# A change to a kernel

A Trainium2 kernel in raw Bass. Each change is traced through the code before it is run; then its result is given, and at the end why.

## The inputs

From the reference program:

~~~python
kernel_name = 'mk_audio_tower_d1_tok_audfeat256_r4_e2315c'
~~~

The reference program's inputs, by name, type and shape:

~~~text
x: float32 [32, 375, 64]
L0_tok_score_proj: float32 [64, 1]
L0_attn_qkv_w: float32 [192, 64]
L0_attn_qkv_b: float32 [192]
L0_attn_proj_w: float32 [64, 64]
L0_attn_proj_b: float32 [64]
L0_attn_logit_scale: float32 [8]
L0_attn_mlp1_w: float32 [96, 2]
L0_attn_mlp1_b: float32 [96]
L0_attn_mlp2_w: float32 [8, 96]
L0_attn_mlp2_b: float32 [8]
L0_ffn_gamma: float32 [64]
L0_ffn_beta: float32 [64]
L0_ffn_Wr: float32 [64, 8]
L0_ffn_br: float32 [8]
L0_ffn_W1: float32 [8, 64, 128]
L0_ffn_b1: float32 [8, 128]
L0_ffn_W2: float32 [8, 128, 64]
L0_ffn_b2: float32 [8, 64]
~~~

## The kernel

This version passes the check below. Parts that the changes do not touch are left out, as marked.

~~~python
import concourse.bass as bass
from concourse import mybir
from contextlib import ExitStack
B, N, C = 32, 375, 64
NSEL = N // 2
H, D = 8, 8
E, HID = 8, 128
META = 96
HALF = (NSEL + 1) // 2
LQ = 2 * HALF
REST = NSEL - HALF
TP, TC = 125, 3
REL = LQ + NSEL - 1
KSCALE = 16.0
WSCALE = 64.0
QW = 32
NCH, CB = 8, 4
CT = 2 * CB
EPS = 1e-5
MAGIC = float(0x5F3759DF)
class Batch:
    def __init__(self, pair, rest):
        self.pair, self.rest = pair, rest
    def __add__(self, d):
        return Batch(self.pair, self.rest + d)
    @property
    def n(self):
        return 2 * self.pair + self.rest
    @property
    def buf(self):
        return self.rest % 2
    @property
    def turn(self):
        return self.pair + self.rest // 2
    def within(self, count):
        return not isinstance(self.pair, int) or 0 <= self.n < count
def passed(eng, sem, value):
    if not isinstance(value, int) or value > 0:
        eng.wait_ge(sem, value)
def held(eng, sem, value, spare):
    passed(eng, sem, value)
    eng.sem_inc(spare, 1)
def audio_tower(nc, x, score_proj, qkv_w, qkv_b, proj_w, proj_b, logit_scale, mlp1_w, mlp1_b,
                mlp2_w, mlp2_b, gamma, beta, Wr, br, W1, b1, W2, b2, rel_log, out):
    f32, f16, i32 = mybir.dt.float32, mybir.dt.float16, mybir.dt.int32
    ALU, ACT, AX = mybir.AluOpType, mybir.ActivationFunctionType, mybir.AxisListType
    bias_dram = nc.dram_tensor("bias_scratch", (3, H, HALF, REL), f16, kind="Internal").ap()
    ctx = ExitStack()
    with ctx:
        def sb(name, shape, dt=f32):
            return ctx.enter_context(nc.sbuf_tensor(name, shape, dt))
        def ps(name, banks):
            return ctx.enter_context(nc.psum_tensor(name, [128, 512 * banks], f32))
        def sem(name):
            return ctx.enter_context(nc.semaphore(name))
        ident = sb("ident", [128, 128])
        ident16 = sb("ident16", [128, 128], f16)
        before = sb("before", [TP, TC, N])
# ... lines 59 to 82 left out
        X = sb("X", [TP, 2, TC, C + 1])
# ... lines 84 to 94 left out
        qkv = sb("qkv", [HALF, 2, 2, 3 * C])
        sq = sb("sq", [HALF, 2, 2 * C])
        nv = sb("nv", [HALF, 4 * H + 2])
        ni = sb("ni", [HALF, 4 * H + 2], i32)
        ny = sb("ny", [HALF, 4 * H + 2])
        nt = sb("nt", [HALF, 4 * H + 2])
        qk_factor = sb("qk_factor", [HALF, 4 * H])
        qn = sb("qn", [HALF, 2, 2 * C])
        stack = sb("stack", [HALF, 2, 2, 2, H, QW], f16)
        qT1 = sb("qT1", [128, 2, LQ], f16)
        kT = sb("kT", [128, 2, 2, 4, LQ], f16)
        qT2 = sb("qT2", [128, 2, LQ], f16)
        V = sb("V", [128, 2, 2, H, QW])
        P = sb("P", [128, 4, 4, LQ])
        oT = sb("oT", [128, 2, LQ])
        rz = sb("rz", [HALF, 16])
        on = sb("on", [HALF, 2, C])
        onT = sb("onT", [C + 1, LQ])
        hsel = sb("hsel", [HALF, B, 2, C])
# ... lines 114 to 156 left out
        MA = ps("MA", 1)
        MB = ps("MB", 1)
        MA16 = MA[:, :].bitcast(f16)
# ... lines 160 to 166 left out
        S = {n: sem(n) for n in names}
# ... lines 168 to 176 left out
        spare = sem("spare")
        out_done = [out_done0, out_done1]
        x_v = x.rearrange("b (p c) f -> b p c f", c=TC)
        FIRST, LAST = 2, B - 6
        def steps(eng, step):
            for t in range(-5, FIRST):
                step(Batch(0, t))
            with eng.Fori(FIRST // 2, LAST // 2) as k:
                step(Batch(k, 0))
                step(Batch(k, 1))
            for t in range(LAST, B + 1):
                step(Batch(0, t))
        def chunk_steps(eng, step):
            for c in range(-2, 2):
                step(Batch(0, c))
            with eng.Fori(1, (NCH - 2) // 2) as k:
                step(Batch(k, 0))
                step(Batch(k, 1))
            for c in range(NCH - 2, NCH):
                step(Batch(0, c))
        block = ctx.enter_context(nc.Block())
        @block.sync
        def _(sp):
            def load_x(b):
                passed(sp, gathered, b.n - 1)
                sp.dma_start(X[:, b.buf, :, 0:C], x_v[b.n, :, :, :]).then_inc(x_loaded[b.buf], 16)
# ... lines 203 to 205 left out
            for tile in range(2):
# ... lines 207 to 212 left out
                src = bass.AP(bias_dram.tensor, bias_dram.offset + 2 * H * HALF * REL + NSEL - HALF * tile,
                              [[REL - 1, HALF], [HALF * REL, H], [1, NSEL]])
                sp.dma_start(bias_q[0:HALF, tile, :, :], src).then_inc(bias_loaded, 16)
            with sp.Fori(1, B // 2) as k:
                load_x(Batch(k, 0))
                load_x(Batch(k, 1))
            def store(c):
                if not c.within(NCH):
                    return
                sp.wait_ge(y_dve, 24 * (c.n + 1))
                for half, rows in ((0, HALF), (1, REST)):
                    dst = out[bass.ds(c.n * CB, CB), half * HALF:half * HALF + rows, :].rearrange("b p f -> p b f")
                    src = yo[0:rows, c.buf, :, :].rearrange("p (b t) f -> p b t f", t=2)[:, :, half, :]
                    sp.dma_start(dst, src).then_inc(out_done[c.buf], 16)
# ... lines 227 to 230 left out
        def _(pool):
            nc.gpsimd.memset(ident[:, :], 0.0).then_inc(const_pool, 1)
            nc.gpsimd.memset(tiny[:, :], -1e-37).then_inc(const_pool, 1)
            nc.gpsimd.iota(place_i[:, :], pattern=[[1, LQ]], base=0, channel_multiplier=0).then_inc(const_pool, 1)
            nc.gpsimd.iota(prio_i[:, :], pattern=[[-1, E]], base=E, channel_multiplier=0).then_inc(const_pool, 1)
            pool.wait_ge(const_pool, 4)
            nc.gpsimd.affine_select(out=ident[:, :], in_=ident[:, :], compare_op=ALU.not_equal, fill=1.0,
                                    base=0, pattern=[[-1, 128]], channel_multiplier=1).then_inc(const_pool, 1)
# ... lines 239 to 242 left out
            def newton(sems, count, base, y, v, t):
                for r in range(3):
                    nc.gpsimd.tensor_tensor(t, y, y, ALU.mult).then_inc(sems, 1)
                    pool.wait_ge(sems, base + 4 * r + 1)
                    nc.gpsimd.tensor_tensor(t, t, v, ALU.mult).then_inc(sems, 1)
                    held(pool, sems, base + 4 * r + 2, spare)
                    nc.gpsimd.tensor_scalar(t, t, -0.5, 1.5, ALU.mult, ALU.add).then_inc(sems, 1)
                    pool.wait_ge(sems, base + 4 * r + 3)
                    nc.gpsimd.tensor_tensor(y, y, t, ALU.mult).then_inc(sems, 1)
                    if r < 2 or count > 12:
                        pool.wait_ge(sems, base + 4 * r + 4)
            def step(t):
                b = t + 1
                if b.within(B):
                    pool.wait_ge(qkv_out, 2 * (b.n + 1))
                    held(pool, pv_done, 4 * (b.n - 1), spare)
                    for tile in range(2):
                        nc.gpsimd.tensor_copy(V[0:HALF, b.buf, tile, :, 0:D],
                                              qkv[:, b.buf, tile, 2 * C:3 * C].rearrange("p (h d) -> p h d", d=D)
                                              ).then_inc(v_done, 1)
                b = t + 2
                if b.within(B):
                    held(pool, t2_ready, b.n - 1, spare)
                    nc.gpsimd.memset(stack[:, b.buf, :, 0, :, 24:25].rearrange("p t h o -> p t (h o)"),
                                     0.0).then_inc(max_clear, 1)
                turn = t + 3
                if turn.within(B + 1):
                    pool.wait_ge(norm_steps, 5 * (turn.n + 1))
                    newton(newton_done, 13, 13 * turn.n, ny[:, :], nv[:, :], nt[:, :])
                    passed(pool, stack_dve, 3 * turn.n - 5)
                    nc.gpsimd.tensor_tensor(qk_factor[:, :], ny[:, 0:4 * H],
                                            qk_scale[:, :, :, :].rearrange("p t q h -> p (t q h)"),
                                            ALU.mult).then_inc(newton_done, 1)
                b = t + 5
                if b.within(B):
                    pool.wait_ge(rank_done, TC * (b.n + 1))
                    held(pool, gathered, b.n - 1, spare)
                    for c in range(TC):
                        nc.gpsimd.tensor_scalar(onehot[:, b.buf, c, :], place[:, :], rank[:, b.buf, c:c + 1],
                                                None, ALU.is_equal).then_inc(onehot_done, 1)
            pool.wait_ge(const_dve, CONST_DVE)
            pool.wait_ge(const_act, CONST_ACT)
            steps(pool, step)
            def bc(v):
                return v.rearrange("p (t o) -> p t o", o=1).broadcast_to([HALF, CT, C])
            def rows(v):
                return v.rearrange("p (o f) -> p o f", o=1).broadcast_to([HALF, CT, C])
            def chunk(c):
# ... lines 291 to 295 left out
                for again in range(2):
                    pool.wait_ge(n_stat, 38 * b.n + 19 * (again + 1))
                    newton(n_pool, 13, at + 14 * again, n_y[:, :], n_v[:, :], n_t[:, :])
                    src = h4 if again == 0 else n_x[:, :, :]
                    nc.gpsimd.tensor_tensor(n_z[:, :, :], src, bc(n_mv[:, :, 0]), ALU.subtract).then_inc(n_pool, 1)
                    pool.wait_ge(n_pool, at + 14 * again + 13)
                    if again == 0:
                        nc.gpsimd.tensor_tensor(n_x[:, :, :], n_z[:, :, :], bc(n_y[:, :]), ALU.mult).then_inc(n_pool, 1)
                        pool.wait_ge(n_pool, at + 14)
                    else:
                        nc.gpsimd.tensor_tensor(n_z[:, :, :], n_z[:, :, :], bc(n_y[:, :]), ALU.mult).then_inc(n_pool, 1)
                        pool.wait_ge(n_pool, at + 28)
                nc.gpsimd.tensor_tensor(n_z[:, :, :], n_z[:, :, :], rows(gam[:, :]), ALU.mult).then_inc(n_pool, 1)
                pool.wait_ge(n_pool, at + 29)
                passed(pool, n_hi, b.n)
                nc.gpsimd.tensor_tensor(n_x[:, :, :], n_z[:, :, :], rows(bet[:, :]), ALU.add).then_inc(n_pool, 1)
                pool.wait_ge(n_pool, at + 30)
                pool.wait_ge(n_hi, b.n + 1)
                nc.gpsimd.tensor_tensor(xs[:, :, C:2 * C], n_x[:, :, :], xs[:, :, 0:C],
                                        ALU.subtract).then_inc(n_pool, 1)
            pool.wait_ge(h_done, B)
            chunk_steps(pool, chunk)
        @block.scalar
        def _(act):
# ... lines 320 to 335 left out
            act.wait_ge(const_pe, 5)
            nc.scalar.activation(w_qkv[0:C, 0:META], MA[0:C, 0:META], ACT.Copy).then_inc(const_act, 1)
            nc.scalar.activation(w_qkv[0:C, META:2 * META], MA[0:C, META:2 * META], ACT.Copy).then_inc(const_act, 1)
            nc.scalar.activation(w_proj[0:C, :], MA[0:C, 192:192 + C], ACT.Copy).then_inc(const_act, 1)
            act.wait_ge(const_dve, 1)
            for half in range(2):
# ... lines 342 to 359 left out
            act.dma_start(bias_dram.rearrange("r h p w -> p (r h) w"),
                          dist16.rearrange("p r h w -> p (r h) w")).then_inc(bias_stored, 16)
            def exps(b, u):
                if not b.within(B):
                    return
                g, tile = u // 2, u % 2
                rows = HALF - tile
                act.wait_ge(s2_ready, 4 * b.n + u + 1)
                passed(act, pv_done, 4 * (b.n - 1) + u + 1)
                sv = s2[0:rows, 1024 * (u % 2):1024 * (u % 2) + 1024].rearrange("p (k c) -> p k c", k=2)[:, :, 0:2 * LQ]
                nc.scalar.activation(P[0:rows, u, :, :].rearrange("p (k j) l -> p k (j l)", k=2), sv, ACT.Exp,
                                     scale=1.0 / KSCALE).then_inc(exp_done, 1)
            def step(t):
                b = t
                if b.within(B):
                    act.wait_ge(t2_ready, b.n + 1)
                    passed(act, s2_ready, 4 * b.n)
                    nc.scalar.activation(qT2[:, :, :], MA16[:, 0:2 * LQ].rearrange("p (g l) -> p g l", g=2),
                                         ACT.Copy).then_inc(t2_out, 1)
                b = t + 1
                if b.within(B):
                    act.wait_ge(t1_ready, b.n + 1)
                    passed(act, s1_ready, 8 * b.n)
                    nc.scalar.activation(qT1[:, :, :], MA16[:, 0:2 * LQ].rearrange("p (g l) -> p g l", g=2),
                                         ACT.Copy).then_inc(t1_out, 1)
                    passed(act, s2_ready, 4 * (b.n - 1))
                    for hh in range(4):
                        q = slice(32 * hh, 32 * hh + 32)
                        nc.scalar.activation(kT[q, b.buf, :, hh, :],
                                             MA16[q, 2 * LQ:4 * LQ].rearrange("p (g l) -> p g l", g=2),
                                             ACT.Copy).then_inc(t1_out, 1)
                b = t + (-1)
                if b.within(B):
                    act.wait_ge(pv_done, 4 * (b.n + 1))
                    passed(act, to_ready, b.n)
                    nc.scalar.activation(oT[:, :, :], MB[:, 0:2 * LQ].rearrange("p (g l) -> p g l", g=2),
                                         ACT.Copy).then_inc(oT_out, 1)
                exps(t, 0)
                b = t + 4
                if b.within(B):
                    act.wait_ge(gathered, b.n + 1)
                    passed(act, gate_steps, 7 * b.n)
                    nc.scalar.activation(sel[:, :, :], MA[0:HALF, 0:2 * (C + 1)].rearrange("p (t f) -> p t f", t=2),
                                         ACT.Copy).then_inc(sel_out, 1)
                    act.wait_ge(sel_out, 2 * b.n + 1)
                    nc.scalar.activation(egate[:, :], sel[:, :, C], ACT.Exp, scale=-1.0).then_inc(sel_out, 1)
                exps(t, 1)
                b = t + (-1)
                if b.within(B):
                    act.wait_ge(onT_ready, b.n + 1)
                    passed(act, pr_ready, b.n)
                    nc.scalar.activation(onT[0:C, :], MB[0:C, 0:LQ], ACT.Copy).then_inc(onT_out, 1)
                b = t + 3
                if b.within(B):
                    act.wait_ge(xnT_ready, b.n + 1)
                    passed(act, qkv_ready, b.n)
                    nc.scalar.activation(xnT[0:C, :], MA[0:C, 0:LQ], ACT.Copy).then_inc(xnT_out, 1)
                exps(t, 2)
                b = t + 2
                if b.within(B):
                    act.wait_ge(stack_dve, 3 * b.n + 1)
                    passed(act, t2_ready, b.n - 1)
                    nc.scalar.activation(stack[:, b.buf, :, :, :, 0:D].rearrange("p t q h d -> p (t q h) d"),
                                         qn[:, :, :].rearrange("p t (g d) -> p (t g) d", d=D),
                                         ACT.Copy).then_inc(stack_hi, 1)
                    for qk, at in ((0, D), (1, 2 * D)):
                        nc.scalar.activation(stack[:, b.buf, :, qk, :, at:at + D],
                                             qn[:, :, qk * C:(qk + 1) * C].rearrange("p t (h d) -> p t h d", d=D),
                                             ACT.Copy).then_inc(stack_hi, 1)
                b = t + 3
                if b.within(B):
                    act.wait_ge(qkv_ready, b.n + 1)
                    passed(act, v_done, 2 * (b.n - 1))
                    passed(act, stack_dve, 3 * (b.n - 2) + 1)
                    pv = MA[0:HALF, 0:6 * C].rearrange("p (t f) -> p t f", t=2)
                    nc.scalar.activation(qkv[:, b.buf, :, :], pv, ACT.Copy).then_inc(qkv_out, 1)
                    passed(act, norm_steps, 5 * b.n + 1)
                    nc.scalar.activation(sq[:, :, :], pv[:, :, 0:2 * C], ACT.Square).then_inc(qkv_out, 1)
                exps(t, 3)
            steps(act, step)
            act.wait_ge(const_pe, 22)
            nc.scalar.activation(b1c[:, :], MB[:, 0:E], ACT.Copy).then_inc(const_act, 1)
            act.wait_ge(const_act, CONST_ACT + 1)
            def chunk(c):
                b = c + 2
                layer = c + 1
                for e in range(E):
# ... lines 447 to 453 left out
                    if e == 5 and b.within(NCH):
                        act.wait_ge(n_pool, 31 * b.n + 30)
                        passed(act, xsT_ready, b.n)
                        nc.scalar.activation(xs[:, :, 0:C], n_x[:, :, :], ACT.Copy).then_inc(n_hi, 1)
                if b.within(NCH):
                    act.wait_ge(xsT_ready, b.n + 1)
                    passed(act, h_ready, E * (b.n - 1))
                    passed(act, lg_ready, b.n - 1)
                    nc.scalar.activation(xsT[:, b.buf, :], MA16[:, 0:CT * HALF], ACT.Copy).then_inc(xsT_out, 1)
                    act.wait_ge(gates, 16 * b.n + 13)
                    nc.scalar.activation(th[:, :], dif[:, :], ACT.Tanh, scale=0.5).then_inc(th_done, 1)
            chunk_steps(act, chunk)
        @block.vector
        def _(dve):
# ... lines 468 to 498 left out
            def split_max(b, n):
                if not b.within(B):
                    return
                half, j = n // 4, n % 4
                dve.wait_ge(s1_ready, 8 * b.n + n + 1)
                nc.vector.tensor_reduce(stack[:, b.buf, half, 0, 2 * j:2 * j + 2, 24:25],
                                        s1[0:HALF, 512 * (n % 2):512 * (n % 2) + 2 * NSEL].rearrange("p (h m) -> p h m", h=2),
                                        AX.X, ALU.max, negate=True).then_inc(neg_max, 1)
            def step(t):
# ... lines 508 to 553 left out
                if last.within(B):
                    dve.wait_ge(on_done, 2 * last.n + 1)
                    nc.vector.tensor_tensor(on[:, :, :].rearrange("p t (g d) -> p (t g) d", d=D), to[:, :, 0:D],
                                            rz[:, :].rearrange("p (g o) -> p g o", o=1).broadcast_to([HALF, 16, D]),
                                            ALU.mult).then_inc(on_done, 1)
                if gated.within(B):
                    dve.wait_ge(gate_steps, k + 2)
# ... lines 561 to 575 left out
                if normed.within(B):
# ... lines 577 to 579 left out
                    nc.vector.tensor_tensor(qn[:, :, :].rearrange("p t (g d) -> p t g d", d=D),
                                            qkv[:, b.buf, :, 0:2 * C].rearrange("p t (g d) -> p t g d", d=D),
                                            qk_factor[:, :].rearrange("p (t g o) -> p t g o", t=2, o=1).broadcast_to([HALF, 2, 2 * H, D]),
                                            ALU.mult).then_inc(stack_dve, 1)
                if scored.within(B):
                    b = scored
                    dve.wait_ge(ranks_row, b.n + 1)
                    passed(dve, onehot_done, TC * (b.n - 1))
                    passed(dve, rank_done, TC * b.n)
                    for c in range(TC):
                        nc.vector.scalar_tensor_tensor(flags[:, c, :], MA[0:TP, 0:N], X[:, b.buf, c, C:C + 1],
                                                       before[:, c, :], ALU.subtract, ALU.is_gt,
                                                       accum_out=rank[:, b.buf, c:c + 1]).then_inc(rank_done, 1)
                split_max(t + 1, 4)
                if gated.within(B):
                    b, k = gated, 7 * gated.n
                    held(dve, gate_steps, k + 3, spare)
                    for half in range(2):
                        nc.vector.bn_stats(stats[:, half, :], hsel[:, bass.ds(b.n, 1), half, :].rearrange("p o f -> p (o f)")
                                           ).then_inc(gate_steps, 1)
# ... lines 600 to 604 left out
                if normed.within(B):
                    b = normed
                    dve.wait_ge(stack_hi, 3 * b.n + 1)
                    for qk, at in ((0, 2 * D), (1, D)):
                        nc.vector.tensor_tensor(stack[:, b.buf, :, qk, :, at:at + D],
                                                qn[:, :, qk * C:(qk + 1) * C].rearrange("p t (h d) -> p t h d", d=D),
                                                stack[:, b.buf, :, qk, :, 0:D], ALU.subtract).then_inc(stack_dve, 1)
                split_max(t + 1, 6)
                if last.within(B):
                    dve.wait_ge(pr_ready, last.n + 1)
                    hb = hsel[:, bass.ds(last.n, 1), :, :].rearrange("p o t f -> p (o t f)")
                    nc.vector.tensor_tensor(hb, hb, MB[0:HALF, 0:2 * C], ALU.add).then_inc(h_done, 1)
                split_max(t + 1, 7)
            dve.wait_ge(c_wscore, 16)
            steps(dve, step)
            dve.wait_ge(c_moe, 160)
            nc.vector.tensor_scalar(w1raw[:, :, :], w1raw[:, :, :], WSCALE, None, ALU.mult)
            nc.vector.tensor_scalar(wr_raw[:, :], wr_raw[:, :], WSCALE, None, ALU.mult).then_inc(const_dve, 1)
# ... lines 623 to 629 left out
            nc.vector.tensor_tensor(b2hl[:, 1, :], b2raw[:, :], b2hl[:, 0, :], ALU.subtract).then_inc(const_dve, 1)
            dve.wait_ge(h_done, B)
            def guess(b, again):
                k = 38 * b.n + 19 * again
# ... lines 634 to 640 left out
                dve.wait_ge(n_stat, k + 16)
                nc.vector.tensor_scalar(n_v[:, :], n_mv[:, :, 1], EPS, None, ALU.add).then_inc(n_stat, 1)
                dve.wait_ge(n_stat, k + 17)
                nc.vector.tensor_scalar(n_i[:, :], n_v[:, :].bitcast(i32), 1, None,
                                        ALU.logical_shift_right).then_inc(n_stat, 1)
                dve.wait_ge(n_stat, k + 18)
                nc.vector.tensor_scalar(n_y[:, :].bitcast(i32), n_i[:, :], -1.0, MAGIC, ALU.mult,
                                        ALU.add).then_inc(n_stat, 1)
            def combine(c, j):
                if not c.within(NCH):
# ... lines 651 to 665 left out
            def b8(v):
                return v.rearrange("p (t o) -> p t o", o=1).broadcast_to([HALF, CT, E])
            def over_e(v):
                return v.rearrange("p (o e) -> p o e", o=1).broadcast_to([HALF, CT, E])
            def chunk(c):
# ... lines 671 to 683 left out
                if b.within(NCH):
# ... lines 685 to 709 left out
                    nc.vector.tensor_scalar(wa[:, :], th[:, :], 0.5, 0.5, ALU.mult, ALU.add)
                    nc.vector.tensor_scalar(wb[:, :], th[:, :], -0.5, 0.5, ALU.mult, ALU.add).then_inc(gates, 1)
                    dve.wait_ge(gates, k + 1)
                    nc.vector.tensor_tensor(oh1[:, :, :], oh1[:, :, :], b8(wa[:, :]), ALU.mult)
                    nc.vector.tensor_tensor(oh2[:, :, :], oh2[:, :, :], b8(wb[:, :]), ALU.mult).then_inc(gates, 1)
                    dve.wait_ge(gates, k + 2)
                    nc.vector.tensor_tensor(wfull[:, b.buf, :, :], oh1[:, :, :], oh2[:, :, :], ALU.add).then_inc(gates, 1)
            chunk_steps(dve, chunk)
        @block.tensor
        def _(pe):
# ... lines 720 to 728 left out
            for r in range(2):
                nc.tensor.transpose(MA[0:C, r * META:(r + 1) * META], w_raw[:, r, :], ident[0:META, 0:META]).then_inc(const_pe, 1)
            nc.tensor.transpose(MA[0:C, 192:192 + C], wp_raw[:, :], ident[0:C, 0:C]).then_inc(const_pe, 1)
            pe.wait_ge(const_act, 2)
            pe.wait_ge(const_dve, 2)
# ... lines 734 to 739 left out
            def row_max(b, n):
                if not b.within(B):
                    return
                half, j = n // 4, n % 4
                g, hh = j // 2, 2 * (j % 2)
                if n < 2:
                    pe.wait_ge(t1_out, 5 * b.n + 3 + 2 * n)
                passed(pe, neg_max, 8 * b.n + n - 1)
                o = s1[0:HALF, 512 * (n % 2):512 * (n % 2) + 2 * NSEL]
                mm(o, ident16[:, 0:HALF], bias_q[:, half, 2 * j:2 * j + 2, :].rearrange("p h m -> p (h m)"),
                   start=True, stop=False)
                mm(o.rearrange("p (h m) -> p h m", h=2), qT1[:, g, half * HALF:(half + 1) * HALF],
                   kT[:, b.buf, g, hh:hh + 2, 0:NSEL], start=False, stop=True).then_inc(s1_ready, 1)
            def logits(b, u):
                if not b.within(B):
                    return
                g, tile = u // 2, u % 2
                rows = HALF - tile
                if u == 0:
                    pe.wait_ge(t2_out, b.n + 1)
                passed(pe, exp_done, 4 * b.n + u - 1)
                for k in range(2):
                    at = 1024 * (u % 2) + 512 * k
                    h0 = 4 * g + 2 * k
                    o = s2[0:rows, at:at + 2 * LQ]
                    for part in range(2):
                        mm(o, ident16[:, 0:rows], bias_k[:, tile, part, h0:h0 + 2, :].rearrange("p h l -> p (h l)"),
                           start=part == 0, stop=part == 1)
                    for j in range(2):
                        last = mm(s2[0:rows, at + j * LQ:at + (j + 1) * LQ],
                                  kT[:, b.buf, g, 2 * k + j, tile * HALF:tile * HALF + rows], qT2[:, g, :],
                                  start=False, stop=True, skip_group_check=True)
                last.then_inc(s2_ready, 1)
            def weigh(b, u):
                if not b.within(B):
                    return
                g, tile = u // 2, u % 2
                pe.wait_ge(exp_done, 4 * b.n + u + 1)
                if u == 0:
                    pe.wait_ge(v_done, 2 * (b.n + 1))
                    passed(pe, h_done, b.n)
                for hh in range(4):
                    last = mm(MB[32 * hh:32 * hh + QW, g * LQ:(g + 1) * LQ], V[:, b.buf, tile, 4 * g + hh, :],
                              P[:, u, hh, :], start=tile == 0, stop=tile == 1, tile_position=(0, 32 * hh),
                              skip_group_check=True)
                last.then_inc(pv_done, 1)
            def step(t):
                b = t
                if b.within(B):
                    pe.wait_ge(neg_max, 8 * (b.n + 1))
                    if (t + 2).within(B):
                        pe.wait_ge(qkv_out, 2 * (t.n + 3))
                    for g in range(2):
                        for half in range(2):
                            last = nc.tensor.transpose(MA16[:, g * LQ + half * HALF:g * LQ + (half + 1) * HALF],
                                                       stack[:, b.buf, half, 0, 4 * g:4 * g + 4, :].rearrange("p h w -> p (h w)"),
                                                       ident16[0:HALF, 0:HALF])
                    last.then_inc(t2_ready, 1)
                weigh(t + (-1), 3)
                b = t + 1
                if b.within(B):
                    pe.wait_ge(stack_dve, 3 * (b.n + 1))
                    pe.wait_ge(stack_hi, 3 * (b.n + 1))
                    pe.wait_ge(max_clear, b.n + 1)
                    if (t + 2).within(B):
                        pe.wait_ge(qkv_out, 2 * (t.n + 3))
                    passed(pe, t2_out, b.n)
                    for qk in range(2):
                        for g in range(2):
                            for half in range(2):
                                at = (2 * qk + g) * LQ + half * HALF
                                last = nc.tensor.transpose(MA16[:, at:at + HALF],
                                                           stack[:, b.buf, half, qk, 4 * g:4 * g + 4, :].rearrange("p h w -> p (h w)"),
                                                           ident16[0:HALF, 0:HALF])
                    last.then_inc(t1_ready, 1)
                logits(t, 0)
                row_max(t + 1, 0)
                row_max(t + 1, 1)
                b = t + 4
                if b.within(B):
                    pe.wait_ge(onehot_done, TC * (b.n + 1))
                    if (t + 1).within(B):
                        pe.wait_ge(t1_out, 5 * (t.n + 2))
                    elif (t + 2).within(B):
                        pe.wait_ge(qkv_out, 2 * (t.n + 3))
                    for half in range(2):
                        for c in range(TC):
                            last = mm(MA[0:HALF, half * (C + 1):(half + 1) * (C + 1)],
                                      onehot[:, b.buf, c, half * HALF:(half + 1) * HALF], X[:, b.buf, c, :],
                                      start=c == 0, stop=c == TC - 1)
                    last.then_inc(gathered, 1)
                b = t + (-1)
                if b.within(B):
                    pe.wait_ge(oT_out, b.n + 1)
                    for half in range(2):
                        for g in range(2):
                            last = nc.tensor.transpose(MB[0:HALF, (2 * half + g) * 128:(2 * half + g + 1) * 128],
                                                       oT[:, g, half * HALF:(half + 1) * HALF], ident[:, :])
                    last.then_inc(to_ready, 1)
                logits(t, 1)
                row_max(t + 1, 2)
                b = t + 5
                if b.within(B):
                    pe.wait_ge(score, 2 * (b.n + 1))
                    passed(pe, sel_out, 2 * b.n - 1)
                    for c in range(TC):
                        last = nc.tensor.transpose(MA[0:TP, c * TP:(c + 1) * TP],
                                                   X[:, b.buf, c, C:C + 1].broadcast_to([TP, TP]), ident[0:TP, 0:TP])
                    last.then_inc(ranks_row, 1)
                row_max(t + 1, 3)
                b = t + (-1)
                if b.within(B):
                    held(pe, on_done, 2 * (b.n + 1), spare)
                    for half in range(2):
                        last = nc.tensor.transpose(MB[0:C, half * HALF:(half + 1) * HALF], on[:, half, :],
                                                   ident[0:HALF, 0:HALF])
                    last.then_inc(onT_ready, 1)
                row_max(t + 1, 4)
                logits(t, 2)
                if b.within(B):
                    pe.wait_ge(onT_out, b.n + 1)
                    for half in range(2):
                        last = mm(MB[0:HALF, half * C:(half + 1) * C], onT[:, half * HALF:(half + 1) * HALF], w_proj[:, :],
                                  start=True, stop=True)
                    last.then_inc(pr_ready, 1)
                b = t + 3
                if b.within(B):
                    if (t + 5).within(B):
                        pe.wait_ge(rank_done, TC * (t.n + 6))
                    elif (t + 4).within(B):
                        pe.wait_ge(sel_out, 2 * (t.n + 4) + 1)
                    held(pe, xn_done, 2 * (b.n + 1), spare)
                    for half in range(2):
                        last = nc.tensor.transpose(MA[0:C, half * HALF:(half + 1) * HALF], xn[:, half, :],
                                                   ident[0:HALF, 0:HALF])
                    last.then_inc(xnT_ready, 1)
                row_max(t + 1, 5)
                row_max(t + 1, 6)
                weigh(t, 0)
                if b.within(B):
                    pe.wait_ge(xnT_out, b.n + 1)
                    for half in range(2):
                        last = mm(MA[0:HALF, half * 3 * C:(half + 1) * 3 * C], xnT[:, half * HALF:(half + 1) * HALF],
                                  w_qkv[:, :], start=True, stop=True)
                    last.then_inc(qkv_ready, 1)
                row_max(t + 1, 7)
                weigh(t, 1)
                logits(t, 3)
                weigh(t, 2)
            pe.wait_ge(const_act, CONST_ACT)
            pe.wait_ge(const_dve, CONST_DVE)
            pe.wait_ge(c_qkvb, 16)
            pe.wait_ge(c_projb, 16)
            pe.wait_ge(bias_loaded, 16 * 6)
            steps(pe, step)
            pe.wait_ge(c_moe, 160)
            pe.wait_ge(h_done, B)
            nc.tensor.transpose(MB[:, 0:E], b1raw[:, :], ident[0:E, 0:E]).then_inc(const_pe, 1)
            pe.wait_ge(const_dve, CONST_DVE + 3)
            def first(c, e):
                if not c.within(NCH):
                    return
                if e == 0:
                    pe.wait_ge(xsT_out, c.n + 1)
                passed(pe, gelu_done, E * c.n + e - 1)
                for k in range(2):
                    at = 1024 * (e % 2) + 512 * k
                    for part in range(2):
                        last = mm(s2[:, at:at + 376], w1s[:, e, part, :], xsT[:, c.buf, 376 * k:376 * (k + 1)],
                                  start=part == 0, stop=part == 1)
                last.then_inc(h_ready, 1)
# ... lines 911 to 942 left out
CONST_DVE = 7
CONST_ACT = 7 + 2 * H
_INS = ["x", "L0_tok_score_proj", "L0_attn_qkv_w", "L0_attn_qkv_b", "L0_attn_proj_w", "L0_attn_proj_b",
# ... lines 946 to 948 left out
def kernel(**inputs):
# ... lines 950 to 957 left out
    for name in _INS:
        a = np.ascontiguousarray(inputs[name])
        arrays[f"in_{name}_dram"] = a
        args.append(nc.dram_tensor(f"in_{name}_dram", a.shape, mybir.dt.from_np(a.dtype), kind="ExternalInput").ap())
    arrays["rel_log_dram"] = rel_log
    args.append(nc.dram_tensor("rel_log_dram", rel_log.shape, mybir.dt.float32, kind="ExternalInput").ap())
    args.append(nc.dram_tensor("out_dram", (B, NSEL, C), mybir.dt.float32, kind="ExternalOutput").ap())
# ... lines 965 to 968 left out
~~~

## The check

Each version is built for the chip and then run in the instruction-level simulator with its race detector on. The run must end, and the outputs must be finite and agree with the reference within bounds. A version can fail by a data race, a semaphore race, a deadlock, NaN or inf, wrong values, a read of memory that it has not written, or a refusal by the build. The simulator fills memory that was never written with NaN and refuses most reads of bytes that still belong to an earlier tile.

## Change 1, to the kernel above

~~~diff
--- before.py
+++ after.py
@@ -101,7 +101,7 @@
         qk_factor = sb("qk_factor", [HALF, 4 * H])
         qn = sb("qn", [HALF, 2, 2 * C])
         stack = sb("stack", [HALF, 2, 2, 2, H, QW], f16)
-        qT1 = sb("qT1", [128, 2, LQ], f16)
+        qT1 = sb("qT1", [128, 2, 2, LQ], f16)
         kT = sb("kT", [128, 2, 2, 4, LQ], f16)
         qT2 = sb("qT2", [128, 2, LQ], f16)
         V = sb("V", [128, 2, 2, H, QW])
@@ -252,14 +252,6 @@
                     if r < 2 or count > 12:
                         pool.wait_ge(sems, base + 4 * r + 4)
             def step(t):
-                b = t + 1
-                if b.within(B):
-                    pool.wait_ge(qkv_out, 2 * (b.n + 1))
-                    held(pool, pv_done, 4 * (b.n - 1), spare)
-                    for tile in range(2):
-                        nc.gpsimd.tensor_copy(V[0:HALF, b.buf, tile, :, 0:D],
-                                              qkv[:, b.buf, tile, 2 * C:3 * C].rearrange("p (h d) -> p h d", d=D)
-                                              ).then_inc(v_done, 1)
                 b = t + 2
                 if b.within(B):
                     held(pool, t2_ready, b.n - 1, spare)
@@ -273,6 +265,14 @@
                     nc.gpsimd.tensor_tensor(qk_factor[:, :], ny[:, 0:4 * H],
                                             qk_scale[:, :, :, :].rearrange("p t q h -> p (t q h)"),
                                             ALU.mult).then_inc(newton_done, 1)
+                b = t + 1
+                if b.within(B):
+                    pool.wait_ge(qkv_out, 2 * (b.n + 1))
+                    held(pool, pv_done, 4 * (b.n - 1), spare)
+                    for tile in range(2):
+                        nc.gpsimd.tensor_copy(V[0:HALF, b.buf, tile, :, 0:D],
+                                              qkv[:, b.buf, tile, 2 * C:3 * C].rearrange("p (h d) -> p h d", d=D)
+                                              ).then_inc(v_done, 1)
                 b = t + 5
                 if b.within(B):
                     pool.wait_ge(rank_done, TC * (b.n + 1))
@@ -370,30 +370,18 @@
                 nc.scalar.activation(P[0:rows, u, :, :].rearrange("p (k j) l -> p k (j l)", k=2), sv, ACT.Exp,
                                      scale=1.0 / KSCALE).then_inc(exp_done, 1)
             def step(t):
+                b = t + (-1)
+                if b.within(B):
+                    act.wait_ge(pv_done, 4 * (b.n + 1))
+                    passed(act, to_ready, b.n)
+                    nc.scalar.activation(oT[:, :, :], MB[:, 0:2 * LQ].rearrange("p (g l) -> p g l", g=2),
+                                         ACT.Copy).then_inc(oT_out, 1)
                 b = t
                 if b.within(B):
                     act.wait_ge(t2_ready, b.n + 1)
                     passed(act, s2_ready, 4 * b.n)
                     nc.scalar.activation(qT2[:, :, :], MA16[:, 0:2 * LQ].rearrange("p (g l) -> p g l", g=2),
                                          ACT.Copy).then_inc(t2_out, 1)
-                b = t + 1
-                if b.within(B):
-                    act.wait_ge(t1_ready, b.n + 1)
-                    passed(act, s1_ready, 8 * b.n)
-                    nc.scalar.activation(qT1[:, :, :], MA16[:, 0:2 * LQ].rearrange("p (g l) -> p g l", g=2),
-                                         ACT.Copy).then_inc(t1_out, 1)
-                    passed(act, s2_ready, 4 * (b.n - 1))
-                    for hh in range(4):
-                        q = slice(32 * hh, 32 * hh + 32)
-                        nc.scalar.activation(kT[q, b.buf, :, hh, :],
-                                             MA16[q, 2 * LQ:4 * LQ].rearrange("p (g l) -> p g l", g=2),
-                                             ACT.Copy).then_inc(t1_out, 1)
-                b = t + (-1)
-                if b.within(B):
-                    act.wait_ge(pv_done, 4 * (b.n + 1))
-                    passed(act, to_ready, b.n)
-                    nc.scalar.activation(oT[:, :, :], MB[:, 0:2 * LQ].rearrange("p (g l) -> p g l", g=2),
-                                         ACT.Copy).then_inc(oT_out, 1)
                 exps(t, 0)
                 b = t + 4
                 if b.within(B):
@@ -414,7 +402,6 @@
                     act.wait_ge(xnT_ready, b.n + 1)
                     passed(act, qkv_ready, b.n)
                     nc.scalar.activation(xnT[0:C, :], MA[0:C, 0:LQ], ACT.Copy).then_inc(xnT_out, 1)
-                exps(t, 2)
                 b = t + 2
                 if b.within(B):
                     act.wait_ge(stack_dve, 3 * b.n + 1)
@@ -426,6 +413,7 @@
                         nc.scalar.activation(stack[:, b.buf, :, qk, :, at:at + D],
                                              qn[:, :, qk * C:(qk + 1) * C].rearrange("p t (h d) -> p t h d", d=D),
                                              ACT.Copy).then_inc(stack_hi, 1)
+                exps(t, 2)
                 b = t + 3
                 if b.within(B):
                     act.wait_ge(qkv_ready, b.n + 1)
@@ -436,6 +424,18 @@
                     passed(act, norm_steps, 5 * b.n + 1)
                     nc.scalar.activation(sq[:, :, :], pv[:, :, 0:2 * C], ACT.Square).then_inc(qkv_out, 1)
                 exps(t, 3)
+                b = t + 2
+                if b.within(B):
+                    act.wait_ge(t1_ready, b.n + 1)
+                    passed(act, s1_ready, 8 * (b.n - 1))
+                    nc.scalar.activation(qT1[:, b.buf, :, :], MA16[:, 0:2 * LQ].rearrange("p (g l) -> p g l", g=2),
+                                         ACT.Copy).then_inc(t1_out, 1)
+                    passed(act, s2_ready, 4 * (b.n - 1))
+                    for hh in range(4):
+                        q = slice(32 * hh, 32 * hh + 32)
+                        nc.scalar.activation(kT[q, b.buf, :, hh, :],
+                                             MA16[q, 2 * LQ:4 * LQ].rearrange("p (g l) -> p g l", g=2),
+                                             ACT.Copy).then_inc(t1_out, 1)
             steps(act, step)
             act.wait_ge(const_pe, 22)
             nc.scalar.activation(b1c[:, :], MB[:, 0:E], ACT.Copy).then_inc(const_act, 1)
@@ -590,6 +590,10 @@
                         nc.vector.scalar_tensor_tensor(flags[:, c, :], MA[0:TP, 0:N], X[:, b.buf, c, C:C + 1],
                                                        before[:, c, :], ALU.subtract, ALU.is_gt,
                                                        accum_out=rank[:, b.buf, c:c + 1]).then_inc(rank_done, 1)
+                if last.within(B):
+                    dve.wait_ge(pr_ready, last.n + 1)
+                    hb = hsel[:, bass.ds(last.n, 1), :, :].rearrange("p o t f -> p (o t f)")
+                    nc.vector.tensor_tensor(hb, hb, MB[0:HALF, 0:2 * C], ALU.add).then_inc(h_done, 1)
                 split_max(t + 1, 4)
                 if gated.within(B):
                     b, k = gated, 7 * gated.n
@@ -610,10 +614,6 @@
                                                 qn[:, :, qk * C:(qk + 1) * C].rearrange("p t (h d) -> p t h d", d=D),
                                                 stack[:, b.buf, :, qk, :, 0:D], ALU.subtract).then_inc(stack_dve, 1)
                 split_max(t + 1, 6)
-                if last.within(B):
-                    dve.wait_ge(pr_ready, last.n + 1)
-                    hb = hsel[:, bass.ds(last.n, 1), :, :].rearrange("p o t f -> p (o t f)")
-                    nc.vector.tensor_tensor(hb, hb, MB[0:HALF, 0:2 * C], ALU.add).then_inc(h_done, 1)
                 split_max(t + 1, 7)
             dve.wait_ge(c_wscore, 16)
             steps(dve, step)
@@ -748,7 +748,7 @@
                 o = s1[0:HALF, 512 * (n % 2):512 * (n % 2) + 2 * NSEL]
                 mm(o, ident16[:, 0:HALF], bias_q[:, half, 2 * j:2 * j + 2, :].rearrange("p h m -> p (h m)"),
                    start=True, stop=False)
-                mm(o.rearrange("p (h m) -> p h m", h=2), qT1[:, g, half * HALF:(half + 1) * HALF],
+                mm(o.rearrange("p (h m) -> p h m", h=2), qT1[:, b.buf, g, half * HALF:(half + 1) * HALF],
                    kT[:, b.buf, g, hh:hh + 2, 0:NSEL], start=False, stop=True).then_inc(s1_ready, 1)
             def logits(b, u):
                 if not b.within(B):
@@ -784,41 +784,38 @@
                               skip_group_check=True)
                 last.then_inc(pv_done, 1)
             def step(t):
+                weigh(t + (-1), 3)
+                row_max(t + 1, 0)
                 b = t
                 if b.within(B):
                     pe.wait_ge(neg_max, 8 * (b.n + 1))
-                    if (t + 2).within(B):
-                        pe.wait_ge(qkv_out, 2 * (t.n + 3))
+                    if (t + 1).within(B):
+                        pe.wait_ge(t1_out, 5 * (t.n + 2))
+                    else:
+                        pe.wait_ge(t2_out, t.n)
                     for g in range(2):
                         for half in range(2):
                             last = nc.tensor.transpose(MA16[:, g * LQ + half * HALF:g * LQ + (half + 1) * HALF],
                                                        stack[:, b.buf, half, 0, 4 * g:4 * g + 4, :].rearrange("p h w -> p (h w)"),
                                                        ident16[0:HALF, 0:HALF])
                     last.then_inc(t2_ready, 1)
-                weigh(t + (-1), 3)
-                b = t + 1
-                if b.within(B):
-                    pe.wait_ge(stack_dve, 3 * (b.n + 1))
-                    pe.wait_ge(stack_hi, 3 * (b.n + 1))
-                    pe.wait_ge(max_clear, b.n + 1)
-                    if (t + 2).within(B):
-                        pe.wait_ge(qkv_out, 2 * (t.n + 3))
-                    passed(pe, t2_out, b.n)
-                    for qk in range(2):
+                row_max(t + 1, 1)
+                b = t + (-1)
+                if b.within(B):
+                    pe.wait_ge(oT_out, b.n + 1)
+                    for half in range(2):
                         for g in range(2):
-                            for half in range(2):
-                                at = (2 * qk + g) * LQ + half * HALF
-                                last = nc.tensor.transpose(MA16[:, at:at + HALF],
-                                                           stack[:, b.buf, half, qk, 4 * g:4 * g + 4, :].rearrange("p h w -> p (h w)"),
-                                                           ident16[0:HALF, 0:HALF])
-                    last.then_inc(t1_ready, 1)
+                            last = nc.tensor.transpose(MB[0:HALF, (2 * half + g) * 128:(2 * half + g + 1) * 128],
+                                                       oT[:, g, half * HALF:(half + 1) * HALF], ident[:, :])
+                    last.then_inc(to_ready, 1)
                 logits(t, 0)
-                row_max(t + 1, 0)
-                row_max(t + 1, 1)
+                row_max(t + 1, 2)
                 b = t + 4
                 if b.within(B):
                     pe.wait_ge(onehot_done, TC * (b.n + 1))
-                    if (t + 1).within(B):
+                    if t.within(B):
+                        pe.wait_ge(t2_out, t.n + 1)
+                    elif (t + 1).within(B):
                         pe.wait_ge(t1_out, 5 * (t.n + 2))
                     elif (t + 2).within(B):
                         pe.wait_ge(qkv_out, 2 * (t.n + 3))
@@ -830,14 +827,13 @@
                     last.then_inc(gathered, 1)
                 b = t + (-1)
                 if b.within(B):
-                    pe.wait_ge(oT_out, b.n + 1)
+                    held(pe, on_done, 2 * (b.n + 1), spare)
                     for half in range(2):
-                        for g in range(2):
-                            last = nc.tensor.transpose(MB[0:HALF, (2 * half + g) * 128:(2 * half + g + 1) * 128],
-                                                       oT[:, g, half * HALF:(half + 1) * HALF], ident[:, :])
-                    last.then_inc(to_ready, 1)
+                        last = nc.tensor.transpose(MB[0:C, half * HALF:(half + 1) * HALF], on[:, half, :],
+                                                   ident[0:HALF, 0:HALF])
+                    last.then_inc(onT_ready, 1)
                 logits(t, 1)
-                row_max(t + 1, 2)
+                row_max(t + 1, 3)
                 b = t + 5
                 if b.within(B):
                     pe.wait_ge(score, 2 * (b.n + 1))
@@ -846,45 +842,57 @@
                         last = nc.tensor.transpose(MA[0:TP, c * TP:(c + 1) * TP],
                                                    X[:, b.buf, c, C:C + 1].broadcast_to([TP, TP]), ident[0:TP, 0:TP])
                     last.then_inc(ranks_row, 1)
-                row_max(t + 1, 3)
                 b = t + (-1)
-                if b.within(B):
-                    held(pe, on_done, 2 * (b.n + 1), spare)
-                    for half in range(2):
-                        last = nc.tensor.transpose(MB[0:C, half * HALF:(half + 1) * HALF], on[:, half, :],
-                                                   ident[0:HALF, 0:HALF])
-                    last.then_inc(onT_ready, 1)
-                row_max(t + 1, 4)
-                logits(t, 2)
                 if b.within(B):
                     pe.wait_ge(onT_out, b.n + 1)
                     for half in range(2):
                         last = mm(MB[0:HALF, half * C:(half + 1) * C], onT[:, half * HALF:(half + 1) * HALF], w_proj[:, :],
                                   start=True, stop=True)
                     last.then_inc(pr_ready, 1)
+                row_max(t + 1, 4)
+                logits(t, 2)
+                row_max(t + 1, 5)
                 b = t + 3
                 if b.within(B):
                     if (t + 5).within(B):
                         pe.wait_ge(rank_done, TC * (t.n + 6))
                     elif (t + 4).within(B):
                         pe.wait_ge(sel_out, 2 * (t.n + 4) + 1)
+                    else:
+                        pe.wait_ge(t2_out, t.n + 1)
                     held(pe, xn_done, 2 * (b.n + 1), spare)
                     for half in range(2):
                         last = nc.tensor.transpose(MA[0:C, half * HALF:(half + 1) * HALF], xn[:, half, :],
                                                    ident[0:HALF, 0:HALF])
                     last.then_inc(xnT_ready, 1)
-                row_max(t + 1, 5)
-                row_max(t + 1, 6)
                 weigh(t, 0)
+                logits(t, 3)
                 if b.within(B):
                     pe.wait_ge(xnT_out, b.n + 1)
                     for half in range(2):
                         last = mm(MA[0:HALF, half * 3 * C:(half + 1) * 3 * C], xnT[:, half * HALF:(half + 1) * HALF],
                                   w_qkv[:, :], start=True, stop=True)
                     last.then_inc(qkv_ready, 1)
+                row_max(t + 1, 6)
+                weigh(t, 1)
                 row_max(t + 1, 7)
-                weigh(t, 1)
-                logits(t, 3)
+                b = t + 2
+                if b.within(B):
+                    pe.wait_ge(stack_dve, 3 * (b.n + 1))
+                    pe.wait_ge(stack_hi, 3 * (b.n + 1))
+                    pe.wait_ge(max_clear, b.n + 1)
+                    if (t + 3).within(B):
+                        pe.wait_ge(qkv_out, 2 * (t.n + 4))
+                    else:
+                        pe.wait_ge(t2_out, t.n + 1)
+                    for qk in range(2):
+                        for g in range(2):
+                            for half in range(2):
+                                at = (2 * qk + g) * LQ + half * HALF
+                                last = nc.tensor.transpose(MA16[:, at:at + HALF],
+                                                           stack[:, b.buf, half, qk, 4 * g:4 * g + 4, :].rearrange("p h w -> p (h w)"),
+                                                           ident16[0:HALF, 0:HALF])
+                    last.then_inc(t1_ready, 1)
                 weigh(t, 2)
             pe.wait_ge(const_act, CONST_ACT)
             pe.wait_ge(const_dve, CONST_DVE)
~~~

### Trace

1. Hunks in order.
- `qT1` grows to `[128, 2, 2, LQ]` f16, indexed by `b.buf`.
- Pool: the V copy (batch t+1) moves behind the memset of `stack` and the newton block.
- ACT: the oT copy moves to the front. The T1 copy moves to the end, for batch t+2 instead of t+1, with `s1_ready` threshold `8 * (b.n - 1)`. `exps(t, 2)` moves behind the stack_hi copies.
- DVE: the `h_done` add moves ahead of `split_max(t + 1, 4)`.
- PE: `row_max` reads `qT1[:, b.buf, ...]`. The step is reordered, with T1 at the end for batch t+2 and new waits on MA before T2, gather, xnT and T1.

2. qT1 and kT reuse. ACT writes `qT1[:, b.buf, :, :]` for b=t+2, and that slot's last reader is batch t. `passed(act, s1_ready, 8 * (b.n - 1))` gives 8(t+1), so all eight row_max of batch t are complete. kT has the same slot readers plus logits of batch t; `s2_ready, 4 * (b.n - 1)` = 4(t+1) covers them. For b=0 and b=1 neither wait is needed. At b=2: s1_ready 8, s2_ready 4. At b=31: 240 and 120. The first read is row_max(b,0), which waits 5b+3 (qT1, kT heads 0 and 1), while n=1 waits 5b+5. The slot is closed both ways. Growth is 752 bytes per partition, and both output and input are three-dimensional.

3. MA, the shared bank, on PE in a middle step t=10. T2(10) waits `t1_out` 60, so batch 11's five copies are out. Gather(14) waits `t2_out` 11. Rank(15) waits `sel_out` 29, batch 14's sel copy. xnT(13) waits `rank_done` 48, batch 15. The qkv matmul waits `xnT_out` 14. T1(12) waits `qkv_out` 28, both reads of batch 13. T2(11) then waits `t1_out` 65, batch 12. Every MA writer follows its predecessor's last reader.

4. MA in the prologue. t=-4: gather(0) waits only onehot_done 3, but Pool makes those after `rank_done` 3. t=-3: gather(1) follows onehot_done 6 similarly; qkv(0) is last. t=-2: gather(2) takes the third branch, `qkv_out` 2, batch 0. T1(0) waits `qkv_out` 4, batch 1. t=-1: gather(3) waits `t1_out` 5, batch 0; T1(1) waits 6. t=0: T2(0) waits `t1_out` 10.

5. MA in the epilogue. t=27: gather(31) waits t2_out 28, and xnT(30) waits `sel_out` 63. t=28: no gather or rank, so xnT(31) takes the new else, `t2_out` 29; T1(30) waits qkv_out 64. t=29: T1(31) takes the else, t2_out 30. t=30: T2 waits t1_out 160. t=31: T2 waits t2_out 31, the copy of batch 30. No hole at the ends. The Fori covers t=2 to 25, where t+5 ≤ 30, so `within` being true for a symbolic pair picks the right branches.

6. The stack tile. Could T1(t+2) or its fills meet T2(t), same slot? ACT stack_hi waits `t2_ready` t+1, and Pool's memset is held on the same. DVE's low parts follow stack_hi. T1 waits stack_dve, stack_hi and max_clear for b+1. split_max writes column 24 only after s1_ready of the same batch, which follows its T1. T2 waits `neg_max` 8(t+1). Ordered.

7. MB. Order is weigh(t-1,3), oT copy, `to` transposes after `oT_out` t, then onT transposes after on_done 2t. The onT copy follows, then pr after `onT_out`, the DVE add after pr_ready, and weigh(t,0) after `h_done` t. Since weigh(t,0) now precedes row_max 6, would the old DVE place behind `split_max(t + 1, 6)` have blocked? It would, and the add moved ahead of split_max 4 removes that cycle. The add needs pr, which PE issues before row_max 4; on PE before it stand row_max 3 (neg_max 8b+2) and rank (sel_out), neither behind the add.

8. s1 and s2. row_max(t+1,0), now ahead of T2(t), waits neg_max 8t+7, which is split_max 6 of batch t, the last user of that bank. logits(t,3), now ahead of the qkv matmul, waits exp_done 4t+2, meaning exps 0 and 1. Those precede exps 2 on ACT, so no cycle arises with ACT's later wait on `qkv_ready`.

9. ACT against PE for a cycle. oT at the front waits pv_done 4t, met by weigh(t-1,3), PE's first item, whose exp is in ACT's prior step. qT2 waits T2(t), whose t1_out came at the end of ACT step t-1. exps 0 needs logits 0, which needs oT_out and t2_out. sel needs gather, then exps 1 needs logits 1 behind onT's transposes. Then ACT takes onT, xnT and stack_hi. stack_hi waits stack_dve 3(t+2)+1; the printed qn multiply sits before scored on DVE. exps 2 needs logits 2, issued before xnT. qkv needs xnT_out, already given. exps 3 needs logits 3. The T1 copy needs T1, which needs qkv_out, given. weigh(t,1) needs exps 1 and weigh(t,2), after T1, exps 2. No cycle.

10. Pool. The V copy behind newton: does newton need it? Newton waits norm_steps 5(t+4) from DVE. ACT's wait on `v_done` 2(t+2) sits at qkv(t+3), after xnT(t+3), which already needs newton(t+3). PE weigh(t,0) wants v_done 2(t+1), from Pool step t-1. V's slot is freed by `pv_done` 4t, PE's first item. Square's wait, norm_steps 5(t+3)+1, falls in the same DVE step before newton. Closed.

11. DVE against PE. PE now issues the onT transposes, held on `on_done` 2t, before row_max 3 instead of after it. If DVE had `split_max(t + 1, 3)` ahead of the printed on multiply, a cycle would form. The places of split_max 0 to 3 are left out (partly left out: step). Splits 0, 1 and 2 may stand anywhere ahead, because row_max 0, 1 and 2 precede onT on PE. `to_ready` now comes earlier than before, and gather also precedes onT, so a sel_out wait ahead of the multiply is safe. The printed lines show no cycle; split 3 has room in the omitted stretch between the multiply and scored.

12. row_max 5 precedes xnT and needs only split 3. row_max 7 needs split 5, and T1 needs stack_dve 3(t+3), printed ahead of split 6, so DVE does not need T1 for it. stack_hi(t+2) reaches ACT before exps 2, matching.

13. Weighing. The riskiest new access is T1(t+2) into MA at the end of the step, closed by `qkv_out` 2(t+4), and the qT1 slot, closed by `8 * (b.n - 1)`. The only remaining doubt is the unprinted place of split_max 3, which could turn into a deadlock. All printed counts fit at both ends, so the forecast is a pass.

Verdict before the run: it passes the check (chance of passing: 84 in 100).

### Result

The version passed the check.

## Why change 1 passed

A near version deadlocked:

~~~text
DeadlockException: Deadlock detected!
simulate(): machine quiescent with 43 timeline(s) still parked — deadlock:
  core 0 I-1512: parked on SemWait { wait: SyncWait { sync_type: semaphore, id: 126, ant_name: Some("qkv_ready"), wait_mode: sem_ge_imm, wait_value: Some(5), wait_reg: None }, receive_overhead_ns: 4 }
  core 0 I-2494: parked on SemWait { wait: SyncWait { sync_type: semaphore, id: 136, ant_name: Some("s1_ready"), wait_mode: sem_ge_imm, wait_value: Some(23), wait_reg: None }, receive_overhead_ns: 7 }
[cut]
~~~

From that version to this one:

~~~diff
--- before.py
+++ after.py
@@ -591,4 +591,8 @@
                                                        before[:, c, :], ALU.subtract, ALU.is_gt,
                                                        accum_out=rank[:, b.buf, c:c + 1]).then_inc(rank_done, 1)
+                if last.within(B):
+                    dve.wait_ge(pr_ready, last.n + 1)
+                    hb = hsel[:, bass.ds(last.n, 1), :, :].rearrange("p o t f -> p (o t f)")
+                    nc.vector.tensor_tensor(hb, hb, MB[0:HALF, 0:2 * C], ALU.add).then_inc(h_done, 1)
                 split_max(t + 1, 4)
                 if gated.within(B):
@@ -611,8 +615,4 @@
                                                 stack[:, b.buf, :, qk, :, 0:D], ALU.subtract).then_inc(stack_dve, 1)
                 split_max(t + 1, 6)
-                if last.within(B):
-                    dve.wait_ge(pr_ready, last.n + 1)
-                    hb = hsel[:, bass.ds(last.n, 1), :, :].rearrange("p o t f -> p (o t f)")
-                    nc.vector.tensor_tensor(hb, hb, MB[0:HALF, 0:2 * C], ALU.add).then_inc(h_done, 1)
                 split_max(t + 1, 7)
             dve.wait_ge(c_wscore, 16)
~~~

The weak point is the `h_done` ring between PE and DVE. This change puts `weigh(t, 0)` ahead of `row_max(t + 1, 6)` on PE, and `weigh(t, 0)` has `passed(pe, h_done, b.n)` ahead of its matmuls. The add that raises `h_done` must therefore not stand behind a split that needs row_max 6.

Here it stands before `split_max(t + 1, 4)` and waits `pr_ready`. PE issues that product before `row_max(t + 1, 4)`, so nothing it needs lies behind the add.

The near version kept the add after `split_max(t + 1, 6)`. At t = 1, `weigh` needs `h_done` 1, from the add of batch 0. That add is queued behind split 6 of batch 2, which waits `s1_ready` 8·2+6+1 = 23, the value in the message. PE cannot reach that row_max. The parked `qkv_ready` 5 fits ACT's `act.wait_ge(qkv_ready, b.n + 1)` for batch 4, whose product also follows `weigh(1, 0)`. The message is cut, so PE's own parked wait is likely but not shown.

In the passing kernel, row_max 6 stood before `weigh(t, 0)`, which protected the late add. The rule comes from the code: each queue stops at its unmet wait, and these waits closed a ring.

On a chip. No chip run of this version is shown, and a pass in the simulator leaves that open.

The trace in hindsight. Step 7 decided it: it found that the old DVE place would have blocked and that the moved add removes the cycle, which the near run confirms. Recounts of steps 3 to 5, 8 and 12 hold: `t1_out` 60, `sel_out` 29, `qkv_out` 28, `neg_max` 8t+7, and the prologue and epilogue branches.

Step 11 rested on left-out lines for the places of splits 0 to 3. The pass settles that no deadlock arises there in the simulator. Step 10 also leaned on the unprinted norm steps of DVE. Step 13 named T1 into `MA` as the riskiest access, while the one fault shown by a run is the ring of step 7; the two waits it cites do hold.

To carry over. When a PE step is reordered so that an instruction waiting on another engine's semaphore moves ahead of a producer, check that the engine raising that semaphore does not first wait on the producer now behind it.
